# A change to a kernel

A Trainium2 kernel in raw Bass. Each change is traced through the code before it is run; then its result is given, and at the end why.

## The inputs

From the reference program:

~~~python
kernel_name = 'mk_decoder_postln_d1_seqx_r4_93de76'
~~~

The reference program's inputs, by name, type and shape:

~~~text
x: float32 [8, 256, 512]
ctx_2048: float32 [8, 256, 512]
L0_attn_Wq: float32 [512, 512]
L0_attn_Wk: float32 [512, 512]
L0_attn_Wv: float32 [512, 512]
L0_attn_Wo: float32 [512, 512]
L0_attn_Wdown: float32 [32, 32]
L0_attn_Wup: float32 [32, 32]
L0_xattn_decay: float32 [1, 16, 1]
L0_ffn_gate_cp: float32 [8134]
L0_ffn_up_cp: float32 [8134]
L0_ffn_down_cp: float32 [8134]
~~~

## The kernel

This version passes the check below. Parts that the changes do not touch are left out, as marked.

~~~python
import numpy as np
import concourse.bass as bass
from concourse import mybir
from contextlib import ExitStack
F32 = mybir.dt.float32
F32R = mybir.dt.float32r
U8 = mybir.dt.uint8
I32 = mybir.dt.int32
ALU = mybir.AluOpType
ACT = mybir.ActivationFunctionType
AX = mybir.AxisListType
P = 128
B, T, D = 8, 256, 512
H, DH = 16, 32
NTOK = B * T
TT = T // P
KT = D // P
MT = H * DH // P
HG = P // DH
INTER = 2048
EPS = 1e-5
NS = INTER * D
NC = max(16, int(NS / 128.9))
ROWS = NS // D
RT = ROWS // P
CELLS = D // P
# ... lines 27 to 29 left out
TGRP = 4
PAD = 8
TAPS = 6
NG = 8
GROUP = INTER // NG
SPAN = 256
# ... lines 36 to 40 left out
BT = 4
BLK = BT * P
NB = NTOK // BLK
MAKERS = 2 * P + JT * P
MASKS = GROUP // 4 + JT * D // 4
def spline_tables():
# ... lines 47 to 58 left out
    coef = np.zeros((TAPS, ROWS, CELLS, 2, 4))
    for piece in range(2):
# ... lines 61 to 69 left out
    coef = coef.reshape(TAPS, RT, P, CELLS * 8).transpose(2, 0, 1, 3).astype(np.float32)
# ... lines 71 to 81 left out
    place = np.zeros((P, RT, SPAN), np.float32)
    for g in range(NG):
        for at, row in enumerate(perm[g]):
# ... lines 85 to 92 left out
    make = np.zeros((NG, P, 2, P), np.float32)
    holds = np.zeros((NG, P, GROUP), np.uint8)
    for g in range(NG):
        for c in range(CELLS):
            k = np.minimum(knot[perm[g], c], P)
            u_ = np.concatenate([[0], np.unique(k)])
            lo, lo2 = min(zip(u_[:-1], u_[1:]), key=lambda v: v[0] + u_[-1] - v[1])
            hi = u_[-1]
            raw = [*range(lo), *range(lo2, hi)]
# ... lines 102 to 121 left out
    take = np.zeros((P, 2, 2, P), np.float32)
# ... lines 123 to 129 left out
    for g in range(NG):
        for j in range(JT):
            for i, row in enumerate(perm[g, j * P:(j + 1) * P]):
                cell, col = row // P, row % P
                assert cell // (2 * CELLS) == j
                at = cell % (2 * CELLS) * 16
# ... lines 136 to 139 left out
    makers = np.concatenate([v.reshape(NG, P, -1) for v in (make, make_down)], 2)
    masks = np.concatenate([words(v) for v in (holds, holds_down)], 2)
# ... lines 142 to 144 left out
def attend(dve, sem, value):
    if not (isinstance(value, int) and value <= 0):
        dve.wait_ge(sem, value)
def build(nc, x_d, ctx_d, wq_d, wk_d, wv_d, wo_d, wdown_d, wup_d, decay_d, gate_d, up_d, down_d,
          coef_d, sel_d, place_d, take_d, moments_d, makers_d, masks_d, out_d):
    top = ExitStack()
    def sem(name):
        return top.enter_context(nc.semaphore(name))
    def sb(stack, name, shape, dt=F32):
        return stack.enter_context(nc.sbuf_tensor(name, shape, dt))
    x_v = x_d.rearrange("b (t p) d -> p b t d", p=P)
    ctx_v = ctx_d.rearrange("b (t p) d -> p b t d", p=P)
    out_v = out_d.rearrange("b (t p) d -> p (b t) d", p=P)
    cps_d = nc.dram_tensor("padded_control_points", [3, PAD + NC + PAD], F32).ap()
    x2_d = nc.dram_tensor("x2", [P, NTOK // P, D], F32).ap()
    with top:
        bank = [top.enter_context(nc.psum_tensor(f"bank{i}", [P, 512], F32)) for i in range(8)]
        ident = sb(top, "ident", [P, P])
# ... lines 163 to 176 stand in the diff
    raw = {n: sb(tmp, f"raw_{n}", [P, MT, D]) for n in "qkvo"}
    woT = sb(tmp, "woT", [P, MT, D])
# ... lines 179 to 184 stand in the diff
    coef = sb(tmp, "coef", [P, TAPS, RT, CELLS * 8])
    sel_words = sb(tmp, "sel", [P, DRIFT * RT // 4], I32)
# ... lines 187 to 207 stand in the diff
                o = splD[n][:].rearrange("p g (s k) -> p s g k", s=NSPAN)[:, 2 * g:2 * g + 2]
                src = src.rearrange("p (s g k) -> p s g k", s=2, g=NG)
            else:
# ... lines 211 to 265 stand in the diff
        @block.tensor
        def _(pe):
            pe.wait_ge(s_ident, 1)
            pe.wait_ge(s_raw["o"], 16)
            for m in range(MT):
                if m >= 2:
                    pe.wait_ge(s_woTc, m - 1)
                for k in range(KT):
                    last = nc.tensor.transpose(bank[4 + m % 2][:, k * P:(k + 1) * P], raw["o"][:, k, m * P:(m + 1) * P], ident[:])
                last.then_inc(s_woT, 1)
            pe.wait_ge(s_diag, 2 * HG * 16)
            for i in range(12):
                n, k = "qkv"[i // 4], i % 4
# ... lines 279 to 285 stand in the diff
                last.then_inc(s_fold, 1)
# ... lines 287 to 293 stand in the diff
                pe.wait_ge(s_dlo, n + 1)
                if i >= 2:
                    pe.wait_ge(s_dTc[i % 2], i // 2)
                if i == 0:
                    pe.wait_ge(s_place, 32)
                for k in range(4):
                    t = 4 * g + k
                    if n < 2:
                        o = bank[6 + i % 2][:, k // 2 * SPAN:(k // 2 + 1) * SPAN]
                        last = nc.tensor.matmul(o, dst[n][:, t, :].bitcast(F32R), place[:, t, :], start=k % 2 == 0, stop=k % 2 == 1)
                    else:
                        last = nc.tensor.transpose(bank[6 + i % 2][:, k * P:(k + 1) * P], dst[n][:, t, :], ident[:])
# ... lines 306 to 311 stand in the diff
                    at = (2 * j + q) * D
                    last = nc.tensor.matmul(bank[i][:], take[:, q, piece, :], down_rows[:, at:at + D], start=q == 0, stop=q == 1)
                last.then_inc(s_dn, 1)
        @block.vector
        def _(dve):
            nc.vector.memset(diag_down[:], 0.0).then_inc(s_zero, 1)
# ... lines 318 to 342 stand in the diff
                    elif n:
                        dve.wait_ge(s_add, n * (TAPS - 1))
                    nc.vector.tensor_tensor(o.rearrange("p t (c e) -> p t c e", e=8),
                                            w, coef[:, k, :, :].rearrange("p t (c e) -> p t c e", e=8), ALU.mult).then_inc(s_mul, 1)
                    if k:
# ... lines 348 to 368 stand in the diff
    VB, OB, XB, RB = (C_, A_), (A_, B_), (C_, A_), (C_, A_)
    xin = sb("xin", [P, TT, D])
    xres = sb("xres", [P, TT, D])
    xT = sb("xT_hi", [P, KT, T], F32R), sb("xT_lo", [P, KT, T], F32R)
    stage = [sb(f"qk_parts{i}", [P, 4, 2, T], F32R) for i in range(MT // 2)]
    stack = sb("qk_stack", [3 * DH, MT // 2, HG, 2, 2, T], F32R)
    V = sb("V", [P, TT, D])
# ... lines 376 to 381 left out
    Rb = sb("inverse_by_query", [P, T])
    y = sb("heads_out", [P, T])
    yT = sb("yT_hi", [P, MT, T], F32R), sb("yT_lo", [P, MT, T], F32R)
# ... lines 385 to 402 stand in the diff
             "xl max ql kl ptv yv yl rinv rwide scan r1 bn1 mv1 x1 t2 bn2 mv2 x2 "
             "size size1 scl ts keep rkeep "
             "ones ve1 rstd1 e1 e2 e3 ve2 rstd2 x2st").split()
    s = {n: sem(f"a_{n}") for n in names}
    s_stk = [sem(f"a_stack{i}") for i in range(MT // 2)]
    NSTK = 3 * HG * 16
    def inc(ins, name, by=1):
        ins.then_inc(s[name], by)
    def wait(eng, name, value):
        attend(eng, s[name], value)
    def is_int(v):
        return isinstance(v, int)
    def pe_xt(pe, nb, kp):
        wait(pe, "xin", 16 * nb + 16)
        if kp == 0:
            wait(pe, "vc", 2 * nb - 1)
        elif is_int(nb) and nb < 2:
            wait(pe, "vc", 2 * nb)
        else:
            wait(pe, "r1", 2 * nb - 3)
        for k2 in range(2):
            for t in range(TT):
                k = 2 * kp + k2
                last = nc.tensor.transpose(XB[kp][:, k2 * T + t * P:k2 * T + (t + 1) * P],
                                           xin[:, t, k * P:(k + 1) * P], ident[:])
        inc(last, "xt")
    def three(pe, out, w, x, first, last):
        (wh, wl), (xh, xl) = w, x
        nc.tensor.matmul(out, wh, xh, start=first, stop=False)
        nc.tensor.matmul(out, wh, xl, start=False, stop=False)
        return nc.tensor.matmul(out, wl, xh, start=False, stop=last)
    def pe_q(pe, nb, m):
        if m == 0:
            wait(pe, "xh", 2 * nb + 2)
            wait(pe, "xl", 2 * nb + 2)
            if is_int(nb) and nb < 2:
                wait(pe, "kl", 4 * nb)
            else:
                wait(pe, "r1", 2 * nb - 2)
        elif m == 2 and not (is_int(nb) and nb < 2):
            wait(pe, "rs1", 2 * nb - 2)
# ... lines 444 to 500 left out
    def pe_ct(pe, b, kp):
# ... lines 502 to 506 left out
        else:
            wait(pe, "rs1", 2 * b - 1)
# ... lines 509 to 514 left out
    def pe_rs(pe, b, t):
        wait(pe, "scan", 4 * b + 4)
        if is_int(b) and b == B - 1:
            wait(pe, "csq" if t == 0 else "r1", 2 * B - t)
        elif is_int(b) and b == B - 2:
            wait(pe, "vc" if t == 0 else "r1", 2 * B - 1 if t == 0 else 2 * B - 3)
# ... lines 521 to 525 left out
    def pe_o(pe, b, t):
        if is_int(b) and b == B - 1:
            wait(pe, "rs1" if t == 0 else "r1", 2 * b)
# ... lines 529 to 537 left out
    def pe_batch(pe, b, proj=True, post=True):
# ... lines 539 to 550 left out
        if proj:
            pe_q(pe, nb, 0)
            pe_k(pe, nb, 0)
            wait(pe, "xl", 2 * nb + 2)
# ... lines 555 to 579 left out
    def act_xh(act, nb, kp):
        wait(act, "xt", 2 * nb + kp + 1)
        wait(act, "v", 2 * nb)
        inc(nc.scalar.copy(xT[0][:, 2 * kp:2 * kp + 2, :], XB[kp][:].rearrange("p (k t) -> p k t", k=2)), "xh")
# ... lines 584 to 615 left out
    def act_rs1(act, b):
        for t in range(TT):
            wait(act, "rs", 2 * b + t + 1)
            wait(act, "t2", 2 * b)
            wait(act, "x2st", 16 * b)
# ... lines 621 to 663 left out
    def dve_xl(dve, nb, kp):
        wait(dve, "xh", 2 * nb + kp + 1)
        inc(nc.vector.tensor_tensor(xT[1][:, 2 * kp:2 * kp + 2, :], XB[kp][:].rearrange("p (k t) -> p k t", k=2),
                                    xT[0][:, 2 * kp:2 * kp + 2, :].bitcast(F32), ALU.subtract), "xl")
# ... lines 668 to 693 left out
    def dve_norms(dve, b, part):
        if part == 0:
            norm_stats(dve, b, 0, "r1")
        elif part == 1:
            wait(dve, "rstd1", b + 1)
            norm_apply(dve, b, 0, r1, rstd[:, 0, :])
            wait(dve, "rs1", 2 * b + 2)
            for t in range(TT):
                wait(dve, "x1", 2 * b + t + 1)
                inc(nc.vector.tensor_tensor(r1[:, t, :], r1[:, t, :], rs1[:, t, :], ALU.mult), "t2")
        elif part == 2:
            wait(dve, "t2", 2 * b + 2)
            inc(nc.vector.tensor_reduce(size[:], r1[:], AX.X, ALU.max, apply_absolute_value=True), "size")
            wait(dve, "size", b + 1)
            inc(nc.vector.tensor_scalar(size1[:], size[:], 1.0, None, ALU.max), "size1")
            wait(dve, "size1", b + 1)
            wait(dve, "e1", b)
            inc(nc.vector.reciprocal(scl[:], size1[:]), "scl")
            wait(dve, "scl", b + 1)
            for t in range(TT):
                inc(nc.vector.tensor_scalar(r1[:, t, :], r1[:, t, :], scl[:, t:t + 1], None, ALU.mult), "ts")
            norm_stats(dve, b, 1, "ts")
            inc(nc.vector.tensor_scalar(mu[:], size1[:], 2.0 ** -64, None, ALU.mult), "keep")
            wait(dve, "mv2", 2 * b + 2)
            wait(dve, "keep", 4 * b + 1)
            inc(nc.vector.tensor_tensor(q1[:], mv[:, 1, :, 1], mu[:], ALU.mult), "keep")
            wait(dve, "keep", 4 * b + 2)
            inc(nc.vector.tensor_tensor(q2[:], q1[:], mu[:], ALU.mult), "keep")
            wait(dve, "keep", 4 * b + 3)
            inc(nc.vector.tensor_scalar(keep[:], q2[:], 1.0 / D, None, ALU.is_lt), "keep")
        else:
            wait(dve, "rstd2", b + 1)
            wait(dve, "keep", 4 * b + 4)
            inc(nc.vector.tensor_tensor(rkeep[:], rstd[:, 1, :], keep[:], ALU.mult), "rkeep")
            wait(dve, "rkeep", b + 1)
            norm_apply(dve, b, 1, x2s, rkeep)
# ... lines 730 to 733 left out
        inc(nc.vector.tensor_tensor(r1[:, t, :], OB[t][:], xres[:, t, :], ALU.add), "r1")
# ... lines 735 to 806 left out
    def pool_rstd1(pool, b):
        wait(pool, "mv1", 2 * b + 2)
        inc(nc.gpsimd.tensor_tensor(ve[:, 0, :], mv[:, 0, :, 1], const[:, 0, :], ALU.add), "ve1")
        wait(pool, "ve1", b + 1)
        inc(nc.gpsimd.tensor_tensor(rstd[:, 0, :], ve[:, 0, :], const[:, 2, :], ALU.pow), "rstd1")
    def pool_rstd2(pool, b):
        wait(pool, "scl", b + 1)
        inc(nc.gpsimd.tensor_tensor(e1[:], scl[:], scl[:], ALU.mult), "e1")
        wait(pool, "e1", b + 1)
        inc(nc.gpsimd.tensor_tensor(e2[:], e1[:], const[:, 0, :], ALU.mult), "e2")
        wait(pool, "e2", b + 1)
        inc(nc.gpsimd.tensor_tensor(e3[:], e2[:], const[:, 1, :], ALU.add), "e3")
        wait(pool, "e3", b + 1)
        wait(pool, "mv2", 2 * b + 2)
        inc(nc.gpsimd.tensor_tensor(ve[:, 1, :], mv[:, 1, :, 1], e3[:], ALU.add), "ve2")
        wait(pool, "ve2", b + 1)
        inc(nc.gpsimd.tensor_tensor(rstd[:, 1, :], ve[:, 1, :], const[:, 2, :], ALU.pow), "rstd2")
    def sp_stack(sp, nb, m):
        wait(sp, "kl", 4 * nb + m + 1)
        for g in range(HG):
            for j, (q, k) in enumerate(((0, 2), (1, 2), (0, 3))):
                sp.dma_start(stack[j * DH:(j + 1) * DH, m // 2, g, :, :, :].bitcast(F32),
                             stage[m // 2][g * DH:(g + 1) * DH, q:k + 1:k - q, :, :].bitcast(F32)).then_inc(s_stk[m // 2], 16)
    def at(v, b):
        return v[:, bass.ds(b, 1), :, :].rearrange("p o t d -> p (o t) d")
    def sp_batch(sp, b, proj=True):
# ... lines 833 to 835 left out
    def pool_rwide(pool, b, m):
        wait(pool, "r", 4 * b + m)
        wait(pool, "rinv", 4 * b + m + 1)
        src = rinv[:].rearrange("p t (g o) -> p t g o", o=1).to_broadcast([P, TT, HG, DH])
        inc(nc.gpsimd.tensor_tensor(rwide[:].rearrange("p t (g o) -> p t g o", g=HG), src,
                                       ones[:].to_broadcast([P, TT, HG, DH]), ALU.mult), "rwide")
    def pool_batch(pool, b, proj=True, xt=True, post=True):
        wait(pool, "r1", 2 * b)
# ... lines 844 to 860 left out
    def pool_store(pool, b):
        wait(pool, "x2", 2 * b + 2)
        inc(pool.dma_start(x2_d[:, bass.ds(2 * b, 2), :], x2s[:]), "x2st", 16)
    with nc.Block() as block:
# ... lines 865 to 897 left out
        def _(dve):
            for kp in range(2):
                dve_xl(dve, 0, kp)
            for m in range(MT):
# ... lines 902 to 904 left out
            dve_batch(dve, 0, post=False)
            dve_batch(dve, 1)
            with dve.Fori(2, B - 1) as b:
                dve_batch(dve, b)
# ... lines 909 to 916 stand in the diff
            inc(nc.gpsimd.memset(ones[:], 1.0), "ones")
            wait(pool, "ones", 1)
            inc(pool.dma_start(cin[:], at(ctx_v, 0)), "ctx", 16)
            wait(pool, "xt", 2)
            inc(pool.dma_start(xin[:], at(x_v, 1)), "xin", 16)
            pool_batch(pool, 0, post=False)
            pool_batch(pool, 1)
            with pool.Fori(2, B - 2) as b:
# ... lines 925 to 934 stand in the diff
                src = bass.AP(decay_d.tensor, g, [[0, DH], [HG, KT], [1, 1]])
                inc(sp.dma_start(dec[g * DH:(g + 1) * DH, :].rearrange("p (k o) -> p k o", o=1), src,
                                 allow_slow_non_contiguous=True), "dec", 16)
            sp_stack(sp, 0, 1)
            sp_stack(sp, 0, 3)
            sp_batch(sp, 0)
# ... lines 941 to 947 stand in the diff
    moments = sb("moments", [P, NG, CELLS, P], F32R)
    makers = [sb(f"makers{i}", [P, MAKERS], F32R) for i in range(2)]
    masks = [sb(f"masks{i}", [P, MASKS], I32) for i in range(2)]
    x2in = sb("x2_in", [P, BT, D])
    res = sb("x2_residual", [P, BT, D])
    xT = sb("x2T_hi", [P, KT, BLK], F32R), sb("x2T_lo", [P, KT, BLK], F32R)
    feat = sb("features_hi", [P, BLK], F32R), sb("features_lo", [P, BLK], F32R)
    w_lo = [sb(f"weights_lo_{n}", [P, NG, GROUP], F32R) for n in ("gate", "up")]
    dn = sb("down_hi", [P, NG, JT, D], F32R), sb("down_lo", [P, NG, JT, D], F32R)
    wt = [sb(f"weights_now{i}", [P, GROUP]) for i in range(2)]
    sg = sb("silu", [P, BLK])
    hm = sb("hidden", [P, BLK])
    hid = sb("hidden_hi", [P, 2, JT, BLK], F32R), sb("hidden_lo", [P, 2, JT, BLK], F32R)
    st6 = sb("ffn_bn_stats", [P, BT, 6])
    mv = sb("ffn_mean_var", [P, BT, 2])
# ... lines 963 to 968 stand in the diff
             "g u silu hm hh hl hused d add bn mv ve rstd y out").split()
    s = {n: sem(f"f_{n}") for n in names}
    s_make = [sem("f_makers_even"), sem("f_makers_odd")]
    s_mask = [sem("f_masks_even"), sem("f_masks_odd")]
    s_mom = [sem(f"f_moments{g}") for g in range(NG)]
    def inc(ins, name, by=1):
        ins.then_inc(s[name], by)
    def wait(eng, name, value):
        attend(eng, s[name], value)
    def job_out(g, k):
        if k < 2:
# ... lines 980 to 1003 stand in the diff
        inc(nc.scalar.copy(job_out(g, k)[0], wt[job % 2][:]), "wh")
    def dve_job(dve, g, k):
        job = NJOB * g + k
        wait(dve, "wa", job + 1)
        if k == 0:
# ... lines 1009 to 1015 stand in the diff
        wait(pool, "wh", job + 1)
        inc(nc.gpsimd.tensor_tensor(lo, wt[job % 2][:], hi.bitcast(F32), ALU.subtract), "wl")
    def pe_xt(pe, n, t, out):
# ... lines 1019 to 1026 stand in the diff
    def act_xh(act, n, t, src):
        wait(act, "xt", BT * n + t + 1)
        inc(nc.scalar.copy(xT[0][:, :, t * P:(t + 1) * P], src[:].rearrange("p (k t) -> p k t", k=KT)), "xh")
    def dve_xl(dve, n, t, src):
        wait(dve, "xh", BT * n + t + 1)
        inc(nc.vector.tensor_tensor(xT[1][:, :, t * P:(t + 1) * P], src[:].rearrange("p (k t) -> p k t", k=KT),
                                    xT[0][:, :, t * P:(t + 1) * P].bitcast(F32), ALU.subtract), "xl")
    def pe_features(pe, n, g):
        if g == 0:
# ... lines 1036 to 1041 stand in the diff
                                        start=k == 0 and h == 0, stop=k == KT - 1 and h == 1)
        inc(last, "f")
    def act_fh(act, n, g):
        wait(act, "f", NG * n + g + 1)
        inc(nc.scalar.copy(feat[0][:], F[:]), "fh")
    def dve_fl(dve, n, g):
        wait(dve, "fh", NG * n + g + 1)
        inc(nc.vector.tensor_tensor(feat[1][:], F[:], feat[0][:].bitcast(F32), ALU.subtract), "fl")
    def three(out, w, x, first, last):
        (wh, wl), (xh, xl) = w, x
        nc.tensor.matmul(out, wh, xh, start=first, stop=False)
        nc.tensor.matmul(out, wh, xl, start=False, stop=False)
        return nc.tensor.matmul(out, wl, xh, start=False, stop=last)
    def pe_gate_up(pe, n, g, j):
        i = NG * n + g
        if j == 0:
            wait(pe, "fl", i + 1)
# ... lines 1059 to 1064 stand in the diff
    def before(n, g):
        if g:
            return n, g - 1
        return None if isinstance(n, int) and n == 0 else (n - 1, NG - 1)
    def pe_down(pe, step, t):
        if step is None:
# ... lines 1071 to 1073 left out
        if t == 0:
            wait(pe, "hl", JT * i + JT)
            if g == NG - 1 or isinstance(n, int) and n == 0:
                wait(pe, "wl", NJOB * g + NJOB)
        if g == 0:
            wait(pe, "add", BT * (n - 1) + t + 1)
# ... lines 1080 to 1086 left out
    def last_block(n):
        return isinstance(n, int) and n == NB - 1
    def jobs_of(n, g):
        return isinstance(n, int) and n == 0 and g + 1 < NG
    def pe_step(pe, n, g):
        prev, make = before(n, g), jobs_of(n, g)
        xt = g == NG - 1 and not last_block(n)
        fill = (lambda k: pe_job(pe, g + 1, k)) if make else lambda k: None
        def turn(t):
# ... lines 1096 to 1104 stand in the diff
        turn(1)
        pe_down(pe, prev, 1)
        fill(2)
# ... lines 1108 to 1122 stand in the diff
        wait(act, "hm", JT * i + j)
        inc(nc.scalar.activation(sg[:], G[:], ACT.Silu), "silu")
    def act_hh(act, n, g, j):
        i = NG * n + g
        wait(act, "hm", JT * i + j + 1)
        if j == 0:
            if g >= 2:
                wait(act, "hused", (NG - 1) * n + g - 1)
            elif g == 1:
                wait(act, "d", BT * n)
            elif not (isinstance(n, int) and n == 0):
                wait(act, "hused", (NG - 1) * n)
        inc(nc.scalar.copy(hid[0][:, g % 2, j, :], hm[:]), "hh")
    def act_step(act, n, g):
        make = jobs_of(n, g)
        xt = g == NG - 1 and not last_block(n)
        def job(k):
            if make:
                act_job(act, g + 1, k)
# ... lines 1142 to 1148 stand in the diff
        turn(0)
        act_hh(act, n, g, 0)
        if make:
            act_job_hi(act, g + 1, 0)
        job(1)
        turn(1)
        job(2)
# ... lines 1156 to 1165 stand in the diff
        job(5)
    def dve_hm(dve, n, g, j):
        i = NG * n + g
        wait(dve, "u", JT * i + j + 1)
        wait(dve, "silu", JT * i + j + 1)
        wait(dve, "hl", JT * i + j)
        inc(nc.vector.tensor_tensor(hm[:], U[:], sg[:], ALU.mult), "hm")
    def dve_hl(dve, n, g, j):
        wait(dve, "hh", JT * (NG * n + g) + j + 1)
        inc(nc.vector.tensor_tensor(hid[1][:, g % 2, j, :], hm[:], hid[0][:, g % 2, j, :].bitcast(F32), ALU.subtract), "hl")
    def dve_add(dve, n, t):
        if t == 0:
            wait(dve, "res", 16 * n + 16)
        wait(dve, "d", BT * n + t + 1)
        inc(nc.vector.tensor_tensor(res[:, t, :], Dn[t][:], res[:, t, :], ALU.add), "add")
    def dve_stats(dve, n, t):
        wait(dve, "add", BT * n + t + 1)
        inc(nc.vector.bn_stats(st6[:, t, :], res[:, t, :]), "bn")
    def dve_aggr(dve, n):
        wait(dve, "bn", BT * n + BT)
# ... lines 1186 to 1188 left out
    def dve_apply(dve, n):
        wait(dve, "rstd", n + 1)
# ... lines 1191 to 1194 left out
    def dve_step(dve, n, g):
        make = jobs_of(n, g)
        xt = g == NG - 1 and not last_block(n)
        ends = g == 0 and before(n, g) is not None
        post = not (isinstance(n, int) and n == 0)
        def job(k):
            if make:
# ... lines 1202 to 1210 stand in the diff
            dve_add(dve, n - 1, 0)
        job(1)
        turn(1)
        if ends:
            dve_add(dve, n - 1, 1)
        job(2)
# ... lines 1217 to 1240 stand in the diff
        inc(nc.gpsimd.tensor_tensor(ve[:], mv[:, :, 1], const[:, 0, :], ALU.add), "ve")
        wait(pool, "ve", n + 1)
        inc(nc.gpsimd.tensor_tensor(rstd[:], ve[:], const[:, 2, :], ALU.pow), "rstd")
    def blocks(eng, step):
        for g in range(NG):
            step(eng, 0, g)
        with eng.Fori(1, NB - 1) as n:
            for g in range(NG):
                step(eng, n, g)
        for g in range(NG):
            step(eng, NB - 1, g)
    with nc.Block() as block:
        @block.sync
# ... lines 1254 to 1262 stand in the diff
            for g in range(2, NG):
                wait(sp, "ws", NJOB * (g - 1))
                sp.dma_start(masks[g % 2][:], masks_d[g]).then_inc(s_mask[g % 2], 16)
# ... lines 1266 to 1271 stand in the diff
                    inc(sp.dma_start(out_v[:, BT * n + t, :], res[:, t, :]), "out", 16)
                wait(sp, "out", 16 * BT * (n + 1))
                if n + 1 < NB:
                    inc(sp.dma_start(res[:], x2_of(n + 1)), "res", 16)
# ... lines 1276 to 1300 left out
        def _(dve):
# ... lines 1302 to 1309 left out
            for t in range(BT):
                dve_add(dve, NB - 1, t)
                dve_stats(dve, NB - 1, t)
            dve_aggr(dve, NB - 1)
# ... lines 1314 to 1329 stand in the diff
_INS = ["x", "ctx_2048", "L0_attn_Wq", "L0_attn_Wk", "L0_attn_Wv", "L0_attn_Wo", "L0_attn_Wdown",
        "L0_attn_Wup", "L0_xattn_decay", "L0_ffn_gate_cp", "L0_ffn_up_cp", "L0_ffn_down_cp"]
def kernel(**inputs):
# ... lines 1333 to 1338 left out
    args = [nc.dram_tensor(n, a.shape, mybir.dt.from_np(a.dtype), kind="ExternalInput").ap() for n, a in arrays.items()]
    args.append(nc.dram_tensor("out_x", (B, T, D), F32, kind="ExternalOutput").ap())
# ... lines 1341 to 1343 left out
~~~

## The check

Each version is built for the chip and then run in the instruction-level simulator with its race detector on. The run must end, and the outputs must be finite and agree with the reference within bounds. A version can fail by a data race, a semaphore race, a deadlock, NaN or inf, wrong values, a read of memory that it has not written, or a refusal by the build. The simulator fills memory that was never written with NaN and refuses most reads of bytes that still belong to an earlier tile.

## Change 1, to the kernel above

~~~diff
--- before.py
+++ after.py
@@ -163,14 +163,19 @@
         splD = [sb(top, f"spline_coef_T_{n}", [P, NG, GROUP], F32R) for n in ("gate", "up")]
         downD = sb(top, "spline_coef_T_down", [P, JT, 2, D], F32R)
         half = sb(top, "constants", [P, 3, 4])
+        norm = {n: sb(top, n, shape) for n, shape in (
+            ("recurrence_plus_one", [P, TT, D]), ("residual", [P, TT, D]), ("bn_stats", [P, 2, TT, 6]),
+            ("mean_var", [P, 2, TT, 2]), ("var_eps", [P, 2, TT]), ("rstd", [P, 2, TT]), ("behind", [P, 1]),
+            *((n, [P, TT]) for n in "size size_one scale scaled_size q1 q2 keep rstd_kept eps1 eps2 eps3".split()))}
         attn = ExitStack()
         wgt = {n: (sb(attn, f"w{n}_hi", [P, KT, D], F32R), sb(attn, f"w{n}_lo", [P, KT, D], F32R))
                for n in "qkvo"}
         setup(nc, sem, sb, bank, ident, splD, downD, half, wgt, cps_d,
               wq_d, wk_d, wv_d, wo_d, wdown_d, wup_d, gate_d, up_d, down_d, coef_d, sel_d, place_d, take_d)
-        attention(nc, sem, lambda *a: sb(attn, *a), bank, ident, half[:, :, 0:TT], wgt, x_v, ctx_v, decay_d, x2_d)
+        late = attention(nc, sem, lambda *a: sb(attn, *a), norm, bank, ident, half[:, :, 0:TT], wgt, x_v,
+                         ctx_v, decay_d, x2_d)
         attn.close()
-        ffn(nc, sem, sb, bank, ident, half, splD, downD, moments_d, makers_d, masks_d, x2_d, out_v)
+        ffn(nc, sem, sb, bank, ident, half, splD, downD, moments_d, makers_d, masks_d, x2_d, out_v, late)
 def setup(nc, sem, sb, bank, ident, splD, downD, half, wgt, cps_d,
           wq_d, wk_d, wv_d, wo_d, wdown_d, wup_d, gate_d, up_d, down_d, coef_d, sel_d, place_d, take_d):
     tmp = ExitStack()
@@ -179,6 +184,7 @@
     diag_down = sb(tmp, "diag_down", [P, P])
     diag_up = sb(tmp, "diag_up", [P, P])
     diag_upT = sb(tmp, "diag_upT", [P, P])
+    folded = [sb(tmp, f"folded{i}", [P, D]) for i in range(2)]
     place = sb(tmp, "place", [P, RT, SPAN], F32R)
     take = sb(tmp, "take", [P, 2, 2, P], F32R)
     down_rows = sb(tmp, "down_rows", [P, ROWS], F32R)
@@ -187,21 +193,25 @@
     sel = sel_words[:].bitcast(U8).rearrange("p (d t) -> p d t", d=DRIFT)
     wide = sb(tmp, "wide_windows", [P, 3, RT, WIDE])
     win = sb(tmp, "windows", [P, 3, RT, WIN])
-    dsum = sb(tmp, "spline_coef", [P, 3, RT, CELLS * 8])
-    dmul = sb(tmp, "spline_term", [P, 2, RT, CELLS * 8])
-    dst = [sb(tmp, f"spline_coef_rows_{n}", [P, RT, P]) for n in range(3)]
+    term = sb(tmp, "spline_term", [P, 2, RT, CELLS * 8])
+    dst = [sb(tmp, f"spline_coef_rows_{n}", [P, RT, P])[:] for n in range(2)]
+    dst.append(raw["q"][:].rearrange("p m d -> p (m d)").rearrange("p (t c) -> p t c", t=RT))
     s_ident0, s_ident = sem("ident_zero"), sem("ident_ready")
     s_raw = {n: sem(f"raw_{n}_loaded") for n in "qkvo"}
     s_zero, s_diag, s_upT = sem("diag_zeroed"), sem("diag_loaded"), sem("diag_upT_ready")
-    s_place, s_dn, s_dnc, s_coef, s_pad, s_wide = sem("place_loaded"), sem("down_taken"), sem("down_taken_copied"), sem("coef_loaded"), sem("cps_padded"), sem("windows_loaded")
-    s_fold, s_hi, s_lo = sem("folded"), sem("fold_hi"), sem("fold_lo")
+    s_coef, s_pad, s_ends = sem("coef_loaded"), sem("cps_copied"), sem("cps_ends_copied")
+    s_wide = [sem(f"windows_loaded_{n}") for n in range(3)]
+    s_place, s_dn, s_dnc = sem("place_loaded"), sem("down_taken"), sem("down_taken_copied")
+    s_fold, s_hi, s_full, s_lo = sem("folded"), sem("fold_hi"), sem("fold_full"), sem("fold_lo")
     s_woT, s_woTc = sem("woT_done"), sem("woT_copied")
     s_win, s_mul, s_add, s_dhi, s_dlo = sem("win_step"), sem("term"), sem("term_added"), sem("dhi"), sem("dlo")
     s_dT, s_dTc = sem("coef_transposed"), [sem("coef_copied_even"), sem("coef_copied_odd")]
+    def dsum(n):
+        return bank[4 + n % 2]
     with nc.Block() as block:
         def copy_taken(copy, i):
             copy(downD[:, i // 2, i % 2, :], bank[i][:]).then_inc(s_dnc, 1)
-        def copy_coef(copy, i, eng):
+        def copy_coef(copy, i):
             n, g = divmod(i, 4)
             src = bank[6 + i % 2][:]
             if n < 2:
@@ -211,55 +221,76 @@
                 o = down_rows[:].rearrange("p (q o) -> p o q", q=4)[:, g * P:(g + 1) * P, :]
                 src = src.rearrange("p (o q) -> p o q", q=4)
             copy(o, src).then_inc(s_dTc[i % 2], 1)
+        def rows_of(n, lo):
+            src = dsum(n)[:].rearrange("p (t o e) -> p t o e", o=1, e=4).to_broadcast([P, RT * 8, 2, 4])
+            o = dst[n].rearrange("p t (c r e) -> p (t c) r e", r=4, e=4)
+            return o[:, :, 2 * lo:2 * lo + 2, :], src
         @block.sync
         def _(sp):
-            for n, (src) in enumerate((gate_d, up_d, down_d)):
+            for n, src in enumerate((gate_d, up_d, down_d)):
                 sp.dma_start(cps_d[n:n + 1, PAD:PAD + NC], src.rearrange("(a n) -> a n", a=1)).then_inc(s_pad, 16)
-                for at, c in ((0, 0), (PAD + NC, NC - 1)):
-                    end = bass.AP(src.tensor, c, [[0, 1], [0, PAD], [1, 1]])
-                    sp.dma_start(cps_d[n:n + 1, at:at + PAD].rearrange("a (n c) -> a n c", c=1), end).then_inc(s_pad, 16)
-            for n, src in zip("qk", (wq_d, wk_d)):
-                sp.dma_start(raw[n][:], src.rearrange("(m p) d -> p m d", p=P)).then_inc(s_raw[n], 16)
+            sp.dma_start(raw["q"][:], wq_d.rearrange("(m p) d -> p m d", p=P)).then_inc(s_raw["q"], 16)
             sp.dma_start(sel_words[:], sel_d).then_inc(s_coef, 16)
-            sp.dma_start(coef[:], coef_d).then_inc(s_coef, 16)
-            sp.wait_ge(s_pad, 9 * 16)
+            sp.wait_ge(s_pad, 3 * 16)
+            sp.wait_ge(s_ends, 6 * 16)
             for n in range(3):
                 for g in range(RT // TGRP):
                     src = bass.AP(cps_d.tensor, n * (PAD + NC + PAD) + PAD + GRPBASE[g] - 2 - (DRIFT - 1) + 1,
                                   [[4, P], [TILESTEP, TGRP], [1, WIDE]])
-                    sp.dma_start(wide[:, n, g * TGRP:(g + 1) * TGRP, :], src).then_inc(s_wide, 16)
+                    sp.dma_start(wide[:, n, g * TGRP:(g + 1) * TGRP, :], src).then_inc(s_wide[n], 16)
         @block.gpsimd
         def _(pool):
-            pool.dma_start(place[:], place_d).then_inc(s_place, 16)
-            pool.dma_start(take[:], take_d).then_inc(s_place, 16)
             nc.gpsimd.memset(ident[:], 0.0).then_inc(s_ident0, 1)
-            for i, v in enumerate((EPS, 1e-36, -0.5)):
-                nc.gpsimd.memset(half[:, i, :], v)
             pool.wait_ge(s_ident0, 1)
             nc.gpsimd.affine_select(out=ident[:], in_=ident[:], compare_op=ALU.not_equal, fill=1.0,
                                     base=0, pattern=[[-1, P]], channel_multiplier=1).then_inc(s_ident, 1)
+            for n, src in enumerate((gate_d, up_d, down_d)):
+                for at, c in ((0, 0), (PAD + NC, NC - 1)):
+                    end = bass.AP(src.tensor, c, [[0, 1], [0, PAD], [1, 1]])
+                    pool.dma_start(cps_d[n:n + 1, at:at + PAD].rearrange("a (n c) -> a n c", c=1), end).then_inc(s_ends, 16)
+            for i, v in enumerate((EPS, 1e-36, -0.5)):
+                nc.gpsimd.memset(half[:, i, :], v)
+            for i in range(16):
+                if i == 4:
+                    pool.dma_start(place[:], place_d).then_inc(s_place, 16)
+                    pool.dma_start(take[:], take_d).then_inc(s_place, 16)
+                n = "qkvo"[i // 4]
+                hi, lo = wgt[n]
+                pool.wait_ge(s_hi, i + 1)
+                pool.wait_ge(s_full, i + 1)
+                nc.gpsimd.tensor_tensor(lo[:, i % 4, :], folded[i % 2][:], hi[:, i % 4, :].bitcast(F32), ALU.subtract).then_inc(s_lo, 1)
         @block.scalar
         def _(act):
+            act.dma_start(raw["o"][:], wo_d.rearrange("(m p) d -> p m d", p=P)).then_inc(s_raw["o"], 16)
             act.wait_ge(s_zero, 2)
             for src, dst_ in ((wdown_d, diag_down), (wup_d, diag_up)):
                 for g in range(HG):
                     act.dma_start(dst_[g * DH:(g + 1) * DH, g * DH:(g + 1) * DH], src).then_inc(s_diag, 16)
-            for n, src in zip("vo", (wv_d, wo_d)):
+            act.dma_start(coef[:], coef_d).then_inc(s_coef, 16)
+            for n, src in zip("kv", (wk_d, wv_d)):
                 act.dma_start(raw[n][:], src.rearrange("(m p) d -> p m d", p=P)).then_inc(s_raw[n], 16)
+            for m in range(MT):
+                act.wait_ge(s_woT, m + 1)
+                nc.scalar.copy(woT[:, m, :], bank[4 + m % 2][:]).then_inc(s_woTc, 1)
             for i in range(16):
-                if i >= 12:
-                    act.wait_ge(s_woT, i - 11)
-                    nc.scalar.copy(woT[:, i - 12, :], bank[4 + i % 2][:]).then_inc(s_woTc, 1)
-            for i in range(16):
+                n = "qkvo"[i // 4]
                 act.wait_ge(s_fold, i + 1)
-                n = "qkvo"[i // 4]
-                if n == "q":
-                    nc.scalar.mul(wgt[n][0][:, i % 4, :], bank[i % 4][:], float(DH) ** -0.5).then_inc(s_hi, 1)
-                else:
-                    nc.scalar.copy(wgt[n][0][:, i % 4, :], bank[i % 4][:]).then_inc(s_hi, 1)
-            for i in range(0, 12, 2):
-                act.wait_ge(s_dT, i + 1)
-                copy_coef(nc.scalar.copy, i, act)
+                for o, done in ((wgt[n][0][:, i % 4, :], s_hi), (folded[i % 2][:], s_full)):
+                    if done is s_full and i >= 2:
+                        act.wait_ge(s_lo, i - 1)
+                    if n == "q":
+                        nc.scalar.mul(o, bank[i % 4][:], float(DH) ** -0.5).then_inc(done, 1)
+                    else:
+                        nc.scalar.copy(o, bank[i % 4][:]).then_inc(done, 1)
+            for n in range(3):
+                act.wait_ge(s_add, (n + 1) * (TAPS - 1))
+                if n == 2:
+                    act.wait_ge(s_fold, MT)
+                o, src = rows_of(n, 0)
+                nc.scalar.copy(o.bitcast(F32R), src).then_inc(s_dhi, 1)
+                for i in range(4 * n, 4 * n + 4, 2 if n == 2 else 1):
+                    act.wait_ge(s_dT, i + 1)
+                    copy_coef(nc.scalar.copy, i)
             for i in range(0, 4, 2):
                 act.wait_ge(s_dn, i + 1)
                 copy_taken(nc.scalar.copy, i)
@@ -279,7 +310,7 @@
                 if k == 0:
                     pe.wait_ge(s_raw[n], 16)
                 if i >= 4:
-                    pe.wait_ge(s_lo, i - 3)
+                    pe.wait_ge(s_full, i - 3)
                 for m in range(MT):
                     last = nc.tensor.matmul(bank[k][:, m * P:(m + 1) * P], raw[n][:, m, k * P:(k + 1) * P],
                                             diag_down[:], start=True, stop=True)
@@ -287,7 +318,7 @@
             pe.wait_ge(s_woTc, MT)
             pe.wait_ge(s_upT, 1)
             for m in range(MT):
-                pe.wait_ge(s_lo, 12 + m - 3)
+                pe.wait_ge(s_full, 12 + m - 3)
                 nc.tensor.matmul(bank[m][:], diag_upT[:], woT[:, m, :], start=True, stop=True).then_inc(s_fold, 1)
             for i in range(12):
                 n, g = divmod(i, 4)
@@ -306,6 +337,7 @@
                 last.then_inc(s_dT, 1)
             for v in s_dTc:
                 pe.wait_ge(v, 6)
+            pe.wait_ge(s_full, 16)
             for i in range(4):
                 j, piece = i // 2, i % 2
                 for q in range(2):
@@ -318,25 +350,28 @@
             nc.vector.memset(diag_up[:], 0.0).then_inc(s_zero, 1)
             dve.wait_ge(s_diag, 2 * HG * 16)
             nc.vector.transpose(diag_upT[:], diag_up[:]).then_inc(s_upT, 1)
-            for i in range(16):
-                dve.wait_ge(s_hi, i + 1)
-                n = "qkvo"[i // 4]
-                hi, lo = wgt[n]
-                nc.vector.scalar_tensor_tensor(lo[:, i % 4, :], bank[i % 4][:], float(DH) ** -0.5 if n == "q" else 1.0,
-                                               hi[:, i % 4, :].bitcast(F32), ALU.mult, ALU.subtract).then_inc(s_lo, 1)
             dve.wait_ge(s_coef, 32)
-            dve.wait_ge(s_wide, 12 * 16)
+            dve.wait_ge(s_woTc, MT)
+            def lows(n):
+                dve.wait_ge(s_dhi, n + 1)
+                o, src = rows_of(n, 1)
+                nc.vector.tensor_tensor(o.bitcast(F32R), src, rows_of(n, 0)[0], ALU.subtract).then_inc(s_dlo, 1)
             for n in range(3):
+                dve.wait_ge(s_wide[n], 4 * 16)
                 src = wide[:, n, :, :]
                 nc.vector.tensor_copy(win[:, n, :, :], src[:, :, DRIFT - 1:DRIFT - 1 + WIN]).then_inc(s_win, 1)
                 for d in range(1, DRIFT):
                     dve.wait_ge(s_win, n * DRIFT + d)
                     m = sel[:, d, :].rearrange("p (t o) -> p t o", o=1).to_broadcast([P, RT, WIN])
                     nc.vector.copy_predicated(win[:, n, :, :], m, src[:, :, DRIFT - 1 - d:DRIFT - 1 - d + WIN]).then_inc(s_win, 1)
-            for n in range(3):
+                if n:
+                    lows(n - 1)
                 dve.wait_ge(s_win, (n + 1) * DRIFT)
+                if n == 2:
+                    dve.wait_ge(s_dlo, 1)
+                sums = dsum(n)[:].rearrange("p (t c) -> p t c", t=RT)
                 for k in range(TAPS):
-                    o = dsum[:, n, :, :] if k == 0 else dmul[:, k % 2, :, :]
+                    o = sums if k == 0 else term[:, k % 2, :, :]
                     w = win[:, n, :, k:k + CELLS].rearrange("p t (c o) -> p t c o", o=1).to_broadcast([P, RT, CELLS, 8])
                     if k >= 3:
                         dve.wait_ge(s_add, n * (TAPS - 1) + k - 2)
@@ -348,21 +383,16 @@
                         dve.wait_ge(s_mul, n * TAPS + k + 1)
                         if k > 1:
                             dve.wait_ge(s_add, n * (TAPS - 1) + k - 1)
-                        nc.vector.tensor_tensor(dsum[:, n, :, :], dsum[:, n, :, :], o, ALU.add).then_inc(s_add, 1)
-                dve.wait_ge(s_add, (n + 1) * (TAPS - 1))
-                src = dsum[:, n, :, :].rearrange("p t (c o e) -> p (t c) o e", o=1, e=4).to_broadcast([P, RT * 8, 2, 4])
-                o = dst[n][:].rearrange("p t (c r e) -> p (t c) r e", r=4, e=4)
-                nc.vector.tensor_copy(o[:, :, 0:2, :].bitcast(F32R), src).then_inc(s_dhi, 1)
-                dve.wait_ge(s_dhi, n + 1)
-                nc.vector.tensor_tensor(o[:, :, 2:4, :].bitcast(F32R), src, o[:, :, 0:2, :], ALU.subtract).then_inc(s_dlo, 1)
-            for i in range(1, 12, 2):
+                        nc.vector.tensor_tensor(sums, sums, o, ALU.add).then_inc(s_add, 1)
+            lows(2)
+            for i in (9, 11):
                 dve.wait_ge(s_dT, i + 1)
-                copy_coef(nc.vector.tensor_copy, i, dve)
+                copy_coef(nc.vector.tensor_copy, i)
             for i in range(1, 4, 2):
                 dve.wait_ge(s_dn, i + 1)
                 copy_taken(nc.vector.tensor_copy, i)
     tmp.close()
-def attention(nc, sem, sb, bank, ident, const, wgt, x_v, ctx_v, decay_d, x2_d):
+def attention(nc, sem, sb, norm, bank, ident, const, wgt, x_v, ctx_v, decay_d, x2_d):
     S, MI = bank[0:4], bank[7]
     A_, B_, C_ = bank[4:7]
     QB, KB = (B_, A_, A_, A_), (C_, B_, B_, B_)
@@ -385,18 +415,14 @@
     cin = sb("ctx_in", [P, TT, D])
     csq = sb("ctx_squared_T", [P, KT, T])
     rsT = sb("recurrence_T", [P, KT, T])
-    rs1 = sb("recurrence_plus_one", [P, TT, D])
+    rs1 = norm["recurrence_plus_one"]
     x2s = rs1
-    r1 = sb("residual", [P, TT, D])
+    r1 = norm["residual"]
     dec = sb("decay", [P, KT])
-    st6 = sb("bn_stats", [P, 2, TT, 6])
-    mv = sb("mean_var", [P, 2, TT, 2])
-    ve = sb("var_eps", [P, 2, TT])
-    rstd = sb("rstd", [P, 2, TT])
-    behind = sb("behind", [P, 1])
+    st6, mv, ve, rstd, behind = (norm[n] for n in "bn_stats mean_var var_eps rstd behind".split())
     ones = sb("ones", [P, 1, 1, 1])
     size, size1, scl, mu, q1, q2, keep, rkeep, e1, e2, e3 = (
-        sb(n, [P, TT]) for n in "size size_one scale scaled_size q1 q2 keep rstd_kept eps1 eps2 eps3".split())
+        norm[n] for n in "size size_one scale scaled_size q1 q2 keep rstd_kept eps1 eps2 eps3".split())
     names = ("xin xres ctx dec "
              "xt q k v s t r y ct rs o "
              "xh qh kh vc exp pta ra yh csq rs1 "
@@ -909,8 +935,7 @@
             dve_batch(dve, B - 1, proj=False)
             for t in range(TT):
                 dve_r1(dve, B - 1, t)
-            for part in range(4):
-                dve_norms(dve, B - 1, part)
+            wait(dve, "rs1", 2 * B)
         @block.gpsimd
         def _(pool):
             inc(pool.dma_start(xin[:], at(x_v, 0)), "xin", 16)
@@ -925,10 +950,7 @@
                 pool_batch(pool, b)
             pool_batch(pool, B - 2, xt=False)
             pool_batch(pool, B - 1, proj=False, xt=False)
-            pool_rstd1(pool, B - 1)
-            pool_rstd2(pool, B - 1)
-            pool_store(pool, B - 1)
-            wait(pool, "x2st", 16 * B)
+            wait(pool, "x2st", 16 * (B - 1))
         @block.sync
         def _(sp):
             for g in range(HG):
@@ -941,7 +963,13 @@
             sp_batch(sp, 1)
             with sp.Fori(2, B - 1) as b:
                 sp_batch(sp, b)
-def ffn(nc, sem, sb_, bank, ident, const, splD, downD, moments_d, makers_d, masks_d, x2_d, out_v):
+    def pool_late(pool):
+        pool_rstd1(pool, B - 1)
+        pool_rstd2(pool, B - 1)
+        pool_store(pool, B - 1)
+    return (lambda dve, part: dve_norms(dve, B - 1, part)), pool_late, lambda eng: wait(eng, "x2st", 16 * B)
+def ffn(nc, sem, sb_, bank, ident, const, splD, downD, moments_d, makers_d, masks_d, x2_d, out_v, late):
+    late_norm, late_pool, wait_stored = late
     st = ExitStack()
     def sb(*a):
         return sb_(st, *a)
@@ -963,6 +991,7 @@
     ve = sb("ffn_var_eps", [P, BT])
     rstd = sb("ffn_rstd", [P, BT])
     Dn, G, U, F, X = bank[0:4], bank[4], bank[5], bank[6], bank[7]
+    FIRST = (X, F, G, U, X, F)
     NJOB = 2 + 2 * JT
     names = ("x2in res xt xh xl f fh fl "
              "w wa ws wh wl "
@@ -980,24 +1009,27 @@
             return splD[k][:, g, :], w_lo[k][:, g, :]
         j, hf = divmod(k - 2, 2)
         return [v[:, g, j, hf * GROUP:(hf + 1) * GROUP] for v in dn]
+    def job_bank(g, k):
+        return X if g else FIRST[k]
     def pe_job(pe, g, k):
         job = NJOB * g + k
         if k == 0:
             pe.wait_ge(s_make[g % 2], 16 * (g // 2 + 1))
-        wait(pe, "ws", job)
+        out = job_bank(g, k)
+        wait(pe, "ws", job if g > 1 or g and k else NJOB - 1 if g else k - 3)
         for piece in range(2):
             if k < 2:
                 w, x = makers[g % 2][:, piece * P:(piece + 1) * P], splD[k][:, g, :]
             else:
                 j, hf = divmod(k - 2, 2)
                 w, x = makers[g % 2][:, (2 + j) * P:(3 + j) * P], downD[:, j, piece, hf * GROUP:(hf + 1) * GROUP]
-            last = nc.tensor.matmul(X[:, piece * GROUP:(piece + 1) * GROUP], w, x, start=True, stop=True)
+            last = nc.tensor.matmul(out[:, piece * GROUP:(piece + 1) * GROUP], w, x, start=True, stop=True)
         inc(last, "w")
     def act_job(act, g, k):
         job = NJOB * g + k
         wait(act, "w", job + 1)
         wait(act, "wl", job - 1)
-        inc(nc.scalar.copy(wt[job % 2][:], X[:, 0:GROUP]), "wa")
+        inc(nc.scalar.copy(wt[job % 2][:], job_bank(g, k)[:, 0:GROUP]), "wa")
     def act_job_hi(act, g, k):
         job = NJOB * g + k
         wait(act, "ws", job + 1)
@@ -1009,7 +1041,7 @@
             dve.wait_ge(s_mask[g % 2], 16 * (g // 2 + 1))
         at = max(k - 1, 0) * GROUP
         m = masks[g % 2][:].bitcast(U8)[:, at:at + GROUP]
-        inc(nc.vector.copy_predicated(wt[job % 2][:], m, X[:, GROUP:2 * GROUP]), "ws")
+        inc(nc.vector.copy_predicated(wt[job % 2][:], m, job_bank(g, k)[:, GROUP:2 * GROUP]), "ws")
     def pool_job(pool, g, k):
         job = NJOB * g + k
         hi, lo = job_out(g, k)
@@ -1019,8 +1051,10 @@
         if t == 0:
             wait(pe, "x2in", 16 * n + 16)
         else:
-            if out is X:
-                wait(pe, "xl", BT * n + t)
+            if out is X and t >= 2:
+                wait(pe, "xl", BT * n + t - 1)
+            elif out is F:
+                wait(pe, "xl" if t >= 2 else "fl", BT * n + t - 1 if t >= 2 else NG * n)
         for k in range(KT):
             last = nc.tensor.transpose(out[:, k * P:(k + 1) * P], x2in[:, t, k * P:(k + 1) * P], ident[:])
         inc(last, "xt")
@@ -1036,6 +1070,8 @@
             wait(pe, "xl", BT * n + BT)
         if isinstance(n, int) and n == 0:
             pe.wait_ge(s_mom[g], 16)
+            if g == 0:
+                wait(pe, "ws", NJOB)
         for k in range(KT):
             for h in range(2):
                 last = nc.tensor.matmul(F[:], moments[:, g, k, :], xT[h][:, k, :],
@@ -1059,6 +1095,8 @@
             if isinstance(n, int) and n == 0:
                 wait(pe, "wl", NJOB * g + 2)
         for w, (bk, name) in enumerate(((G, "g"), (U, "u"))):
+            if w and j == 0 and jobs_of(n, g):
+                pe_job(pe, g + 1, 0)
             wait(pe, "silu" if w == 0 else "hm", JT * i + j)
             o = slice(j * P, (j + 1) * P)
             inc(three(bk[:], (splD[w][:, g, o], w_lo[w][:, g, o]), [v[:] for v in feat], True, True), name)
@@ -1096,9 +1134,8 @@
             if xt:
                 if t == 0 and isinstance(n, int) and n == 0:
                     wait(pe, "ws", NJOB * NG)
-                pe_xt(pe, n + 1, t, X)
+                pe_xt(pe, n + 1, t, (X, F)[t % 2])
         pe_gate_up(pe, n, g, 0)
-        fill(0)
         turn(0)
         pe_down(pe, prev, 0)
         fill(1)
@@ -1108,15 +1145,15 @@
         turn(2)
         pe_gate_up(pe, n, g, 1)
         turn(3)
+        fill(3)
         if not xt and not (last_block(n) and g == NG - 1):
             pe_features(pe, n, g + 1)
-        fill(3)
+        fill(4)
         pe_down(pe, prev, 2)
-        fill(4)
+        fill(5)
         if xt:
             pe_features(pe, n + 1, 0)
         pe_down(pe, prev, 3)
-        fill(5)
     def act_silu(act, n, g, j):
         i = NG * n + g
         wait(act, "g", JT * i + j + 1)
@@ -1142,7 +1179,7 @@
                 act_job_hi(act, g + 1, k)
         def turn(t):
             if xt:
-                act_xh(act, n + 1, t, X)
+                act_xh(act, n + 1, t, (X, F)[t % 2])
         act_silu(act, n, g, 0)
         if make:
             act_job(act, g + 1, 0)
@@ -1156,10 +1193,13 @@
         turn(2)
         act_silu(act, n, g, 1)
         turn(3)
+        if make:
+            act_job(act, g + 1, 3)
+        act_hh(act, n, g, 1)
+        if make:
+            act_job_hi(act, g + 1, 3)
         if not xt and not (last_block(n) and g == NG - 1):
             act_fh(act, n, g + 1)
-        act_hh(act, n, g, 1)
-        job(3)
         job(4)
         if xt:
             act_fh(act, n + 1, 0)
@@ -1202,9 +1242,9 @@
                 dve_job(dve, g + 1, k)
         def turn(t):
             if xt:
-                dve_xl(dve, n + 1, t, X)
+                dve_xl(dve, n + 1, t, (X, F)[t % 2])
+        job(0)
         dve_hm(dve, n, g, 0)
-        job(0)
         turn(0)
         dve_hl(dve, n, g, 0)
         if ends:
@@ -1217,24 +1257,27 @@
         turn(2)
         dve_hm(dve, n, g, 1)
         turn(3)
+        job(3)
+        dve_hl(dve, n, g, 1)
         if not xt and not (last_block(n) and g == NG - 1):
             dve_fl(dve, n, g + 1)
-        dve_hl(dve, n, g, 1)
         if ends:
             dve_add(dve, n - 1, 2)
-        job(3)
         job(4)
         if xt:
             dve_fl(dve, n + 1, 0)
         if ends:
             dve_add(dve, n - 1, 3)
         job(5)
-        if post and g == 1:
+        if not post:
+            if g < 4:
+                late_norm(dve, g)
+        elif g == 1:
             for t in range(BT):
                 dve_stats(dve, n - 1, t)
-        elif post and g == 2:
+        elif g == 2:
             dve_aggr(dve, n - 1)
-        elif post and g == 3:
+        elif g == 3:
             dve_apply(dve, n - 1)
     def pool_rstd(pool, n):
         wait(pool, "mv", BT * n + BT)
@@ -1254,9 +1297,9 @@
         def _(sp):
             def x2_of(n):
                 return x2_d[:, BT * n:BT * n + BT, :]
+            sp.dma_start(masks[0][:], masks_d[0]).then_inc(s_mask[0], 16)
             inc(sp.dma_start(x2in[:], x2_of(0)), "x2in", 16)
-            for g in range(2):
-                sp.dma_start(masks[g][:], masks_d[g]).then_inc(s_mask[g], 16)
+            sp.dma_start(masks[1][:], masks_d[1]).then_inc(s_mask[1], 16)
             inc(sp.dma_start(res[:], x2_of(0)), "res", 16)
             wait(sp, "xt", BT)
             inc(sp.dma_start(x2in[:], x2_of(1)), "x2in", 16)
@@ -1266,6 +1309,8 @@
             for n in range(NB):
                 if n + 2 < NB:
                     wait(sp, "xt", BT * (n + 2))
+                    if n + 2 == NB - 1:
+                        wait_stored(sp)
                     inc(sp.dma_start(x2in[:], x2_of(n + 2)), "x2in", 16)
                 for t in range(BT):
                     wait(sp, "y", BT * n + t + 1)
@@ -1314,16 +1359,22 @@
             dve_apply(dve, NB - 1)
         @block.gpsimd
         def _(pool):
+            pool.dma_start(makers[0][:], makers_d[0]).then_inc(s_make[0], 16)
             for g in range(NG):
-                if g < 2:
-                    pool.dma_start(makers[g][:], makers_d[g]).then_inc(s_make[g], 16)
                 pool.dma_start(moments[:, g, :, :], moments_d[g]).then_inc(s_mom[g], 16)
+                if g == 0:
+                    pool.dma_start(makers[1][:], makers_d[1]).then_inc(s_make[1], 16)
+                elif g == 1:
+                    for k in range(NJOB):
+                        pool_job(pool, 0, k)
             for g in range(NG):
-                for k in range(NJOB):
+                for k in range(NJOB) if g else ():
                     pool_job(pool, g, k)
                 if g + 2 < NG:
                     wait(pool, "wl", NJOB * (g + 1))
                     pool.dma_start(makers[g % 2][:], makers_d[g + 2]).then_inc(s_make[g % 2], 16)
+                if g == 4:
+                    late_pool(pool)
             for n in range(NB):
                 pool_rstd(pool, n)
     st.close()
~~~

### Trace

1. Inventory, in diff order.
   - Top level: `norm` moves r1, rs1, stats and rstd tiles to `top`; `attention` returns `late`.
   - Setup buffers: `folded` x2 added; `dsum` becomes bank 4/5; `dst[2]` aliases `raw["q"]`.
   - Setup semaphores: s_ends, s_wide[n] and s_full are new; s_coef is now raised from SP and ACT.
   - Setup engines: the lo subtraction moves from DVE to Pool; ACT writes hi and folded; coefficient copies 0-7, 8, 10 are on ACT, 9, 11 on DVE.
   - Setup PE: waits s_full, and s_full 16 before the take.
   - Attention end: DVE drops its four norm parts, and Pool drops rstd1, rstd2 and the store of batch 7.
   - FFN jobs: `job_bank` with FIRST; ws waits change; transposes alternate X and F; jobs are reordered.
   - FFN late work: DVE calls `late_norm(dve, g)` in steps g<4 of block 0; Pool calls `late_pool` at g == 4; SP calls `wait_stored` before x2in of block 3.

2. Is `dsum` the right size for a bank? RT = 2048/128 = 16, CELLS*8 = 32, so 512 fp32 = 2 KiB, exactly one bank. `nc.vector.tensor_tensor(sums, sums, o, ALU.add)` has one PSUM input and one SBUF input; `lows` reads src from PSUM and the hi rows from SBUF. The Trainium skill's PSUM page allows one PSUM tensor input per VectorE instruction, and both meet that.

3. Do banks 4 and 5 collide? DVE waits `s_woTc, MT` first, so PE's transposes and ACT's copies there are over. n=0 sums in bank 4 end at s_add 5; ACT reads bank 4, then raises s_dhi 1; `lows(0)` waits for that. n=1 uses bank 5, read by ACT after s_add 10. n=2 returns to bank 4 behind `dve.wait_ge(s_dlo, 1)`, which follows s_dhi 1. No overlap remains.

4. Is `raw["q"]` free when dst[2] is written? ACT waits `s_fold, MT` = 4, which covers folds 0-3, the only readers of raw q. Its 4*512 = 2048 elements equal RT*P. `lows(2)` follows s_dhi 3. Sound.

5. Folded slots: at i=2 ACT waits s_lo 1 before rewriting folded[0]; at i=15 it waits s_lo 14, meaning Pool finished i=13 in folded[1]. Pool waits both s_hi and s_full. PE's fold i=4 waits s_full 1; the full copy is the second read of bank 0 on ACT, whose queue is strict FIFO. Folds 12-15 wait s_full 9-12. Pool reads SBUF only. Closed.

6. Transposed copies: PE at i=9 waits s_dTc[1] >= 4, met by ACT copies 1, 3, 5, 7; at i=11 it waits 5, met by DVE copy 9, which itself needs s_dT 10. The two incrementers are chained through PE. Each counter totals 6. Place and take loads are issued at Pool i=4, after only s_hi 4 and s_full 4, which do not depend on them. s_pad 48, s_ends 96, s_wide 64 each and s_coef 32 match their issue counts.

7. Space. The longer-lived norm tiles add 2*4096 + 96 + 32 + 16 + 16 + 4 + 88 = 8444 bytes to the FFN phase. Its printed tiles total about 189,700 bytes with ident, constants, splD and downD, so about 198,200 against roughly 212,992. Setup drops 6144 + 8192 and adds 4096 + 8444. No overflow appears.

8. First job banks: NJOB = 6. Jobs 0-5 use X, F, G, U, X, F. Job 4 waits `ws` 1, job 5 waits `ws` 2, freeing X and F. Job (1,0) waits ws 5, which frees X from job 4. `pe_features` for g = 0 waits ws 6 before F. DVE's copy_predicated follows `wa`, so ACT's read of the same bank is over. These close.

9. Alternating transposes: for block 1, t=1 on F waits `fl` NG*1 = 8, all features of block 0. t=2 on X waits xl 5, i.e. t=0 read. t=3 on F waits xl 6. Features of block 1 wait xl 8. Closed.

10. Late work: what does DVE wait for, and who raises it? In block 0, `post` is False, so each step g<4 ends with `late_norm(dve, g)`. At g=0, part 0 is the stats, behind a_r1. At g=1, part 1 begins `wait(dve, "rstd1", b + 1)` with b = 7, so a_rstd1 must be 8. `pool_rstd1` raises it once per batch, and the batch 7 call was removed from the attention tail; it now stands only in `pool_late`.

11. When does Pool reach `late_pool`? Its loop runs g = 1, 2, 3, 4, each with six `pool_job(pool, g, k)`, and the call sits under `if g == 4`, after the jobs of g=4. `pool_job(3, 0)` is job 18 and waits `wait(pool, "wh", job + 1)` = 19. That increment is ACT's `act_job_hi(3, 0)`, which waits `ws` 19. `ws` 19 comes from `dve_job(3, 0)`, which `dve_step` traces as `dve_job(dve, g + 1, k)` in step g=2.

12. Could step 2 on DVE run earlier? DVE issues in order, and `late_norm(dve, 1)` is the last thing in step (0,1), after `job(5)` of g=2. At that point ws = 18. DVE is held at rstd1 8; Pool can finish jobs 12-17 (g=2) and is then held at wh 19; ACT is held at ws 19 inside step 2. So DVE waits for Pool, Pool for ACT and ACT for DVE. The parts of `pool_rstd1` are not reachable before job 29.

13. Could another increment bring rstd1 to 8? The body of `pool_batch` is partly left out, but `pool_rstd1(pool, B - 1)` stood after the last batch, and `wait(pool, "ve1", b + 1)` paces one increment per batch. Seven are raised before the FFN. The left-out start of the FFN's DVE stream does not alter steps 1 and 2 of block 0.

14. The SP side: `wait_stored` needs x2st 128 from `pool_store`, which is also behind the same stop. Blocks 0-2 of x2 cover batches 0-5, stored earlier under `wait(pool, "x2st", 16 * (B - 1))`, so no premature read precedes the stop.

15. Weighing: the setup rewrites, bank sharing and aliasing close on printed waits. The ring in steps 10-12 holds on every schedule: the late norm at g=1 needs Pool work placed after jobs that DVE makes in its steps g=2 and g=3. The forecast is that the run stops in FFN block 0 after DVE's step 1, with no output written.

Verdict before the run: it deadlocks (chance of passing: 4 in 100).

### Result

The version deadlocked.

~~~text
DeadlockException: Deadlock detected!
simulate(): machine quiescent with 48 timeline(s) still parked — deadlock:
  core 0 I-3967: parked on SemWait { wait: SyncWait { sync_type: semaphore, id: 202, ant_name: Some("f_ws"), wait_mode: sem_ge_imm, wait_value: Some(24), wait_reg: None }, receive_overhead_ns: 0 }
  core 0 I-4200: parked on SemWait { wait: SyncWait { sync_type: semaphore, id: 202, ant_name: Some("f_ws"), wait_mode: sem_ge_imm, wait_value: Some(19), wait_reg: None }, receive_overhead_ns: 29 }
~~~

## Trying a fix

Steps 10-12 found it: of the waits shown, f_ws 19 fits job 18's consumers and f_ws 24 the SP mask load for g = 5. A repair must split `pool_late` by group: rstd1 after jobs g=1, rstd2 after g=3, store after g=4.

~~~diff
--- before.py
+++ after.py
@@ -964,8 +964,11 @@
             with sp.Fori(2, B - 1) as b:
                 sp_batch(sp, b)
-    def pool_late(pool):
-        pool_rstd1(pool, B - 1)
-        pool_rstd2(pool, B - 1)
-        pool_store(pool, B - 1)
+    def pool_late(pool, g):
+        if g == 1:
+            pool_rstd1(pool, B - 1)
+        elif g == 3:
+            pool_rstd2(pool, B - 1)
+        elif g == 4:
+            pool_store(pool, B - 1)
     return (lambda dve, part: dve_norms(dve, B - 1, part)), pool_late, lambda eng: wait(eng, "x2st", 16 * B)
 def ffn(nc, sem, sb_, bank, ident, const, splD, downD, moments_d, makers_d, masks_d, x2_d, out_v, late):
@@ -1374,6 +1377,5 @@
                     wait(pool, "wl", NJOB * (g + 1))
                     pool.dma_start(makers[g % 2][:], makers_d[g + 2]).then_inc(s_make[g % 2], 16)
-                if g == 4:
-                    late_pool(pool)
+                late_pool(pool, g)
             for n in range(NB):
                 pool_rstd(pool, n)
~~~

Pool's rstd1 needs DVE's end of step 0, rstd2 the end of step 2 and the store the end of step 3. Each follows jobs that DVE made in that same step, so no wait points forward. Counts stay at rstd1 8, rstd2 8 and x2st 128. The risk is a fault later in the FFN that the stop hid, such as bank sharing in left-out lines; the printed waits close. Chance of passing: 80 in 100.

The patched version passed the check.

The run confirms the split: Pool's three pieces now each precede the DVE norm part or SP load that needs them; the patched version was not run on a chip. It cures the ring, and every moved piece stays in the FFN, so no part of the change is given up. "f_ws 19 fits job 18's consumers" misses the waiter: ACT stops at its hm wait ahead of its own wait for ws 19, so the waiter is PE's job (3,1), job 19, which reuses bank X. "A repair must split" is too strong: with Pool's late work after its last job and DVE's late parts 1 to 3 at the end of step g=7, no wait would point forward either. The try's counts for rstd1, rstd2 and x2st rest on the left-out body of `pool_batch`.

## Why change 1 failed

The rule that decides is code order: each engine waits in its own stream, so a wait also depends on everything queued ahead of its producer. Before the change, DVE's norm parts and Pool's rstd1, rstd2 and store stood in the attention tail, with no FFN job in front of them. A chip would hang too; the Trainium skill's page on debugging hangs lists unsatisfiable semaphore waits as a cause.

The trace in hindsight. The forecast was right, and steps 10 to 12 decided it. One detail in step 12 is false: "ACT is held at ws 19 inside step 2". `act_hh(act, 0, 2, 0)` stands before `act_job_hi(act, 3, 0)` and waits for hm 2*2+0+1 = 5, while DVE has raised 4; ACT stops there. The ring is unchanged, since hm 5 is also DVE's. Step 13 rested on the left-out body of `pool_batch` for its count of seven rstd1 increments; the deadlock fits that count. The patched version passed with the setup, bank and FIRST changes untouched, so the closures in steps 2 to 9 met no objection from the checker.

To carry over. When work is moved within or between in-order streams, list for each wait that moved, or whose producer moved, the producer's position and everything queued ahead of it, and check that none of that needs, directly or through another engine, a later step of the waiting engine.
